# A change to a kernel

A Trainium2 kernel in raw Bass. Each change is traced through the code before it is run; then its result is given, and at the end why.

## The inputs

From the reference program:

~~~python
kernel_name = 'mk_adaln_ffn_d2_seqx_r4_7b3b1c'
~~~

The reference program's inputs, by name, type and shape:

~~~text
x: float32 [2, 1024, 256]
cond_64: float32 [2, 64]
mask_BxS_bf1: bool [2, 1024]
L0_cond_wt: float32 [8, 256]
L0_cond_wg: float32 [8, 64]
L0_cond_w_gate: float32 [8, 256, 128]
L0_cond_w_up: float32 [8, 256, 128]
L0_cond_w_down: float32 [8, 128, 256]
L0_cond_sw_gate: float32 [256, 256]
L0_cond_sw_up: float32 [256, 256]
L0_cond_sw_down: float32 [256, 256]
L0_ffn_router_w: float32 [8, 256]
L0_ffn_expert_gate: float32 [8, 256, 512]
L0_ffn_expert_up: float32 [8, 256, 512]
L0_ffn_expert_down: float32 [8, 512, 256]
L0_ffn_shared_gate: float32 [256, 512]
L0_ffn_shared_up: float32 [256, 512]
L0_ffn_shared_down: float32 [512, 256]
L1_cond_g_norm: float32 [256]
L1_cond_Wq: float32 [256, 1024]
L1_cond_Wkv: float32 [256, 128]
L1_cond_q_scale: float32 [64]
L1_cond_k_scale: float32 [64]
L1_cond_null_attn_bias: float32 [16]
L1_cond_w0: float32 [1, 256]
L1_cond_b0: float32 [256]
L1_cond_g0: float32 [256]
L1_cond_w1: float32 [256, 256]
L1_cond_b1: float32 [256]
L1_cond_g1: float32 [256]
L1_cond_w2: float32 [256, 16]
L1_cond_b2: float32 [16]
L1_cond_Wout: float32 [1024, 256]
L1_cond_g_out: float32 [256]
L1_ffn_Wr: float32 [256, 8]
L1_ffn_W1: float32 [8, 256, 1024]
L1_ffn_W2: float32 [8, 1024, 256]
~~~

## The kernel

This version passes the check below. Parts that the changes do not touch are left out, as marked.

~~~python
import numpy as np
import concourse.bass as bass
# ... lines 3 to 8 stand in the diff
U32 = mybir.dt.uint32
ALU = mybir.AluOpType
ACT = mybir.ActivationFunctionType
AX = mybir.AxisListType.X
P = 128
BATCH, SEQ, D = 2, 1024, 256
TOK = BATCH * SEQ
KT = D // P
NT = TOK // P
BLK = 512
NB = TOK // BLK
TPB = BLK // P
E = 8
HEADS, DH = 16, 64
NCH = HEADS * DH // P
NQ = SEQ // P
HG = 4
NHG = HEADS // HG
UNITS = NQ * NHG
# ... lines 28 to 31 left out
LROW = P - 1 + SEQ
PAR = {}
_at = 0
for _n, _w in (("w0", 2), ("b0", 2), ("g0", 2), ("b1", 2), ("g1", 2), ("gn", 2), ("go", 2), ("qs", 1),
               ("ks", 1), ("nk", 1), ("nab", 16), ("nv", 1), ("b2", 1)):
# ... lines 37 to 41 left out
MOE = [dict(mt=1, sh=2, pair=True, top=2), dict(mt=4, sh=4, pair=True, top=1),
       dict(mt=8, sh=0, pair=False, top=2)]
NBLK = [TOK * m["top"] // SB + E - 1 for m in MOE[:2]]
ETILES = (3, 2)
assert sum(ETILES) * P == CAP
SLOTS = [NBLK[0] * SB, NBLK[1] * SB, E * CAP]
NTAB = max(NBLK) + 1
# ... lines 49 to 55 stand in the diff
    blocks = NBLK[l] if l < 2 else E * len(ETILES)
    return NB * MOE[l]["sh"] + blocks * MOE[l]["mt"]
def build(nc, A):
    ctx = ExitStack()
    with ctx:
        def sb(name, shape, dt=F32):
            return ctx.enter_context(nc.sbuf_tensor(name, shape, dt))
        def sem(name):
            return ctx.enter_context(nc.semaphore(name))
        xT = sb("xT", [P, KT, TOK])
        cst = sb("cst", [P, C_END])
        par = sb("par", [P, PAR_END])
        wbuf = [sb(f"wbuf{i}", [P, 4096]) for i in range(2)]
        wsh = sb("wsh", [P, 3072])
# ... lines 70 to 82 stand in the diff
        bits = sb("bits", [P, BITS // 2 * STEP], I32)
        put_i = sb("put_i", [P, 2 * NT], U32)
        get_i = sb("get_i", [P, 2 * NT], U32)
        btab = sb("btab", [P, NTAB], I32)
        ps = ctx.enter_context(nc.psum_tensor("ps", [P, 8 * BLK], F32))
        def bank(i, n=BLK):
            return ps[:, i * BLK:i * BLK + n]
# ... lines 90 to 113 left out
        cmpb = sb("cmpb", [P, P], BF16)
        cmpc = sb("cmpc", [P, (STEP - 1) * P], BF16)
        stdc, rstd = [sm(928, 4), sm(1136, 4)], [sm(932, 4), sm(1140, 4)]
        qs8, knull, kn1, kn2 = sm(936, 1), sm(937, 2), sm(939, 1), sm(940, 1)
# ... lines 118 to 126 left out
        vsel = sm(1216, 2 * HEADS)
        pnull = sb("pnull", [P, BATCH * NQ * HEADS])
        yT = TA[:, 0:KT * TOK].rearrange("p (k t) -> p k t", k=KT)
        aT = TA[:, KT * TOK:2 * KT * TOK].rearrange("p (k t) -> p k t", k=KT)
# ... lines 131 to 137 left out
        zrow = PB[:, 6912:6912 + D]
        ablk = [TA[:, 12288:16384].rearrange("p (c t) -> p c t", c=NCH),
                PB[:, 4096:8192].rearrange("p (c t) -> p c t", c=NCH)]
# ... lines 141 to 145 left out
        lnb = [lout, wsh[:, 0:1024].rearrange("p (k t) -> p k t", k=KT)]
# ... lines 147 to 149 left out
        lrow = PB[0:HEADS, 5664:5664 + LROW]
        qraw = [wbuf[0][:, c * BLK:(c + 1) * BLK] for c in range(8)] + [wbuf[1][:, c * BLK:(c + 1) * BLK] for c in (0, 5, 6, 7)]
        qsq = [wbuf[1][:, (1 + i) * BLK:(2 + i) * BLK] for i in range(2)]
        qout = [wbuf[1][:, (3 + i) * BLK:(4 + i) * BLK] for i in range(2)]
        wqk = PB[:, 4096:4096 + KT * 9 * P].rearrange("p (k m) -> p k m", k=KT)
        wv = PB[:, 6400:6400 + KT * DH].rearrange("p (k m) -> p k m", k=KT)
        bsel = PB[0:18, 6528:6528 + 9 * P]
# ... lines 157 to 170 stand in the diff
                for l in range(3)]
        ys_d = [nc.dram_tensor(f"slots_out{l}", (SLOTS[l], D), F32, kind="Internal").ap() for l in range(3)]
        p_d = nc.dram_tensor("null_prob", (HEADS, TOK), F32, kind="Internal").ap()
        pr_d = nc.dram_tensor("null_share", (HEADS, TOK), F32, kind="Internal").ap()
        r_d = nc.dram_tensor("attn_rden", (HEADS, TOK), F32, kind="Internal").ap()
        const_in = sem("const_in")
        relw_in = sem("relw_in")
        wsh_in = sem("wsh_in")
        ln_src, ln_mean, ln_xc, ln_sq = sem("ln_src"), sem("ln_mean"), sem("ln_xc"), sem("ln_sq")
        ln_var, ln_std, ln_rstd, ln_bc, ln_out = (sem("ln_var"), sem("ln_std"), sem("ln_rstd"), sem("ln_bc"),
                                                  sem("ln_out"))
        silu_done, w1_done, w2_done, rows_done, rows_out = (sem("silu_done"), sem("w1_done"), sem("w2_done"),
                                                            sem("rows_done"), sem("rows_out"))
        logits_done, top_diff, top_exp = sem("logits_done"), sem("top_diff"), sem("top_exp")
        ge_ready, ge_count = sem("ge_ready"), sem("ge_count")
        tie_ready, tie_count = sem("tie_ready"), sem("tie_count")
        rank_ready, rank_count = sem("rank_ready"), sem("rank_count")
        score_done, rows_in, zeroed = sem("score_done"), sem("rows_in"), sem("zeroed")
        M = []
        for l in range(3):
# ... lines 191 to 195 left out
            M.append({n: sem(f"m{l}_{n}") for n in names})
        got_in = [sem(f"got_in{i}") for i in range(RING)]
        GOT = [16 * (NT // RING) * sum(m["top"] for m in MOE[:l]) for l in range(3)]
        dchain, cap_chain, att_chain = sem("dve_chain"), sem("cap_chain"), sem("att_chain")
        q_sqfree, q_tr, q_rnT = sem("q_sqfree"), sem("q_tr"), sem("q_rnT")
        pool_init = sem("pool_init")
        qkv_w_in, wout_in = sem("qkv_w_in"), sem("wout_in")
        q_mm, q_copied, q_sq, q_n2, q_std, q_rn, q_rb, q_norm = (
            sem("q_mm"), sem("q_copied"), sem("q_sq"), sem("q_n2"), sem("q_std"), sem("q_rn"), sem("q_rb"),
            sem("q_norm"))
        q_out = [sem("q_out0"), sem("q_out1")]
        v_mm, v_done, lrev_done = sem("v_mm"), sem("v_done"), sem("lrev_done")
        nk_sq, nk_mm, nk_std, nk_done = sem("nk_sq"), sem("nk_mm"), sem("nk_std"), sem("nk_done")
# ... lines 209 to 223 stand in the diff
        LN_REL, LN_QKV, LN_PROJ = 0, 4, 8
        def lane(i):
            return i % 2 if i < LN_QKV else 0
        class Blocks:
            def __init__(self, l):
                if l < 2:
                    self.nw = (4, 2)[l]
                    self.blocks = [dict(nt=SB // P, w=i, row=i * SB, fresh=True) for i in range(self.nw)]
                    self.turns, self.rest = divmod(NBLK[l], self.nw)
# ... lines 233 to 241 left out
        def wslot(l, w):
            return wbuf[w // 2][:, w % 2 * 2048:(w % 2 + 1) * 2048] if l == 0 else wbuf[w]
# ... lines 244 to 248 left out
        for qt in range(NQ):
            EV.append(_e)
            _e += NHG * 2 * len(groups(qt))
        EV_B = _e
        TR_B = 2 * EV_B
        def tr_index(u, h, g):
            qt, hg = divmod(u, NHG)
            n = len(groups(qt))
            return 2 * EV[qt] + (hg * HG + h) * n + g
        TB = (4, 5, 2, 3, 0, 1)
        def tr_bank(u, h, g):
            return TB[(h * len(groups(u // NHG)) + g) % len(TB)]
        def ev_engine(u, h, g):
            return (h * len(groups(u // NHG)) + g) % 2
        def ev_index(u, h, g):
            qt, hg = divmod(u, NHG)
            n = len(groups(qt))
            return EV[qt] + hg * 2 * n + (h * n + g) // 2
# ... lines 267 to 269 left out
        def _(sp):
            def zero_slots(l):
                n = SLOTS[l] // P
                sp.dma_start(xs_d[l][0:SLOTS[l], :].rearrange("(p n) d -> p n d", n=n),
                             zrow.unsqueeze(1).broadcast_to((P, n, D))).then_inc(zeroed, 16)
# ... lines 275 to 283 left out
            def shared_weights(l):
                sp.dma_start(wsh[:, 0:wcols(MOE[l]["sh"], True)], A[f"wsh{l}"]).then_inc(wsh_in, 16)
            def blocks(l):
                m, bl, src, mt, ss = M[l], BL[l], A[f"wexp{l}"], MOE[l]["mt"], NB * MOE[l]["sh"]
                ncol = wcols(mt, MOE[l]["pair"])
                def weights(it, k):
                    w = k % bl.n if l < 2 else bl.blocks[k]["w"]
                    if l < 2:
                        ex = sp.value_load(btab[0:1, bass.ds(it * bl.n + k, 1)], min_val=0, max_val=E - 1)
                    else:
                        ex = it * 2 + w
                    sp.dma_start(wslot(l, w)[:, 0:ncol], src[bass.ds(ex, 1)].rearrange("a p n -> (a p) n"))\
                      .then_inc(m[f"w{w}"], 16)
                def load(it, k):
                    b = bl.blocks[k]
                    sp.dma_start(rin[k % 2][:, 0:b["nt"], :],
                                 xs_d[l][bass.ds(it * bl.rows_turn + b["row"], b["nt"] * P), :]
# ... lines 301 to 323 left out
                if l < 2:
                    for k in range(2, bl.n):
                        step(first, k, k)
                    with sp.Fori(1, bl.turns) as it:
# ... lines 328 to 331 left out
                else:
# ... lines 333 to 335 left out
                    with sp.Fori(1, bl.turns) as it:
# ... lines 337 to 348 left out
                sp.dma_start(dst, src).then_inc(qkv_w_in, 16)
            sp.wait_ge(M[1]["acc"], NB)
            for h in range(HEADS):
                sp.dma_start(TA[:, h * SEQ:(h + 1) * SEQ],
                             bass.AP(l_d.tensor, h * LROW, [[1, P], [1, SEQ]])).then_inc(toep_in, 16)
            for b in range(NB):
# ... lines 355 to 370 stand in the diff
                for u in range(UNITS):
                    qt, hg = divmod(u, NHG)
                    if hg == 0 and 1 <= qt < NQ - 1:
                        sp.wait_ge(sim_done, (b * UNITS + qt * NHG) * HG)
                        load_q(qt + 1)
                    sp.wait_ge(o_copied, b * UNITS + u + 1)
                    sp.dma_start(o_d[:, hg * 2:hg * 2 + 2, bass.ds(b * SEQ + qt * P, P)], obuf[u % 2][:, :, :])\
                      .then_inc(o_out[u % 2], 16)
                    sp.dma_start(d_d[hg * HG:(hg + 1) * HG, bass.ds(b * SEQ + qt * P, P)],
                                 dbuf[u % 2][DH:DH + 1, :].rearrange("a (h q) -> a h q", h=HG))\
                      .then_inc(o_out[u % 2], 16)
                for i in range(2):
                    sp.wait_ge(o_out[i], (b + 1) * (UNITS * 16))
# ... lines 384 to 386 left out
            def load_scale(b):
                for par_ in range(2):
                    for j in range(2):
                        sp.dma_start(rden[j][par_ * 64:par_ * 64 + 64, :, :],
                                     bass.AP(r_d.tensor, (par_ + 8 * j) * TOK + b * BLK,
                                             [[0, 64], [2 * TOK, 4], [1, BLK]])).then_inc(scale_in, 16)
            sp.dma_start(dcmp, d_d.rearrange("h (a t) -> (h a) t", a=8)).then_inc(den_in, 16)
            sp.wait_ge(pn_cp, 1)
# ... lines 395 to 410 stand in the diff
                    load_ab(b)
                if b:
                    sp.wait_ge(ab_scaled, b)
                load_scale(b)
            sp.wait_ge(proj_mm, NB)
            blocks(2)
# ... lines 417 to 420 left out
        def _(pe):
            mm = nc.tensor.matmul
            def mean_pe(i, src):
                pe.wait_ge(ln_src, i + 1)
                for k in range(KT):
                    last = mm(bank(3 * lane(i)), meanm, src[:, k, :], start=(k == 0), stop=(k == KT - 1))
                last.then_inc(ln_mean, 1)
            def var_pe(i):
                pe.wait_ge(ln_sq, i + 1)
                for t in range(TPB):
                    for k in range(KT):
                        last = mm(bank(3 * lane(i) + 1)[:, t:t + 1], sq[lane(i)][:, k, t * P:(t + 1) * P], meanm[:, 0:1],
                                  start=(k == 0), stop=(k == KT - 1))
                last.then_inc(ln_var, 1)
            def spread_pe(i):
                pe.wait_ge(ln_rstd, i + 1)
                for t in range(TPB):
                    last = mm(bank(3 * lane(i) + 2)[:, t * P:(t + 1) * P],
                              rstd[lane(i)][:, t:t + 1].broadcast_to((P, P)), ident, start=True, stop=True)
                last.then_inc(ln_bc, 1)
            def relpos_pe(r):
                n = r // 4
                for b in range(2):
# ... lines 444 to 450 left out
                    elif n == 0:
                        pe.wait_ge(silu_done, b + 1)
                        for mt_ in range(KT):
                            for k in range(KT):
                                last = mm(bank(3 * b + 2 * mt_), w1sb[:, k * D + mt_ * P:k * D + (mt_ + 1) * P],
                                          louts[b][:, k, :], start=(k == 0), stop=(k == KT - 1))
                        last.then_inc(w1_done, 1)
                    else:
                        pe.wait_ge(silu_done, 2 + b + 1)
                        for k in range(KT):
                            last = mm(bank(3 * b + 1)[0:HEADS, :], w2sb[:, k * HEADS:(k + 1) * HEADS], louts[b][:, k, :],
# ... lines 462 to 467 left out
            def logits_pe(l, src):
                for t in range(NT):
                    o = bank(7)[:, t * E:(t + 1) * E]
                    for k in range(KT):
                        last = mm(o, src[:, k, t * P:(t + 1) * P], wrt[:, (l * KT + k) * E:(l * KT + k + 1) * E],
                                  start=(k == 0), stop=(k == KT - 1 and l > 0))
                    if l == 0:
                        b = t * P // SEQ
                        last = mm(o, cond[0:64, b:b + 1].broadcast_to((64, P)), wg[0:64, :], start=False, stop=True)
                last.then_inc(logits_done, 1)
            def ranks_pe(l, n):
                for i in range(2):
                    pe.wait_ge(rank_ready, n * 2 + i + 1)
                    mm(bank(7)[:, 0:P], ones_bf[:, :] if i == 0 else tri_bf[:, :], cmpb[:, :], start=True, stop=True)\
# ... lines 482 to 522 left out
            def blocks_pe(l):
# ... lines 524 to 563 left out
                base = NB * MOE[l]["sh"]
# ... lines 565 to 590 left out
            mm(bank(5)[:, 0:1], b64, kn1, start=True, stop=True).then_inc(nk_mm, 1)
# ... lines 592 to 603 left out
            def n2_mm(b, c):
                pe.wait_ge(q_sq, b * 9 + c + 1)
                for t in range(TPB):
                    o = bank(5)[:, (t * 9 + c) * 2:(t * 9 + c) * 2 + 2]
                    last = mm(o, qsq[c % 2][:, t * P:(t + 1) * P], sel2, start=True, stop=True)
                last.then_inc(q_n2 if c == 8 else q_sqfree, 1)
            def spread_norm(b, c):
# ... lines 611 to 615 left out
                mm(bank(6 + n % 2), bsel[:, c * P:(c + 1) * P], rnT, start=True, stop=True).then_inc(q_rb, 1)
# ... lines 617 to 621 left out
            for b in range(NB):
                pe.wait_ge(ln_out, LN_QKV + b + 1)
                nxt = LN_QKV + b + 1
                for c in range(9):
# ... lines 626 to 631 left out
                    for k in range(KT):
                        last = mm(bank(3 + n % 2), wqk[:, k, c * P:(c + 1) * P], (lrev if c == 8 else lnb[b % 2])[:, k, :],
# ... lines 634 to 654 left out
                for t in range(TPB):
                    for k in range(KT):
                        last = mm(bank(1)[:, t * DH:(t + 1) * DH], lrev[:, k, t * P:(t + 1) * P], wv[:, k, :],
# ... lines 658 to 663 left out
            pe.wait_ge(nk_done, 2)
            with pe.Fori(0, BATCH) as b:
                ub = b * UNITS
                def left(u, banks):
                    last = {}
                    for h in range(HG):
                        for g in range(len(groups(u // NHG))):
                            if tr_bank(u, h, g) in banks:
                                last[ev_engine(u, h, g)] = ev_index(u, h, g) + 1
                    for e in sorted(last):
                        pe.wait_ge(evac[e], b * EV_B + last[e])
# ... lines 675 to 684 stand in the diff
                        if u * HG + h >= 2:
# ... lines 686 to 697 stand in the diff
                for u in range(UNITS):
                    qt, hg = divmod(u, NHG)
                    n = 0
                    done = []
                    for h in range(HG):
                        pe.wait_ge(exp_done, (ub + u) * HG + h + 1)
                        for g, (k0, k1) in enumerate(groups(qt)):
# ... lines 705 to 707 left out
                            if n == 2:
                                pe.wait_ge(added, (ub + u + 1) * HG)
# ... lines 710 to 715 left out
                    if u + 1 < UNITS:
                        sims(u + 1)
                    for e in range(2):
                        pe.wait_ge(evac[e], b * EV_B + EV[qt] + (hg + 1) * 2 * len(groups(qt)))
                    if u >= 1:
                        pe.wait_ge(o_copied, ub + u)
                    for kt in range(qt + 1):
                        last = mm(bank(6)[0:DH + 1, :], vcur[:, (NQ - 1 - qt + kt) * (DH + 1):(NQ - qt + kt) * (DH + 1)],
                           probT[:, kt, :, :].rearrange("p h q -> p (h q)"), start=(kt == 0), stop=(kt == qt))
                    last.then_inc(av_done, 1)
            pe.wait_ge(pn_done, BATCH * UNITS)
            for b in range(BATCH):
                last = nc.tensor.transpose(bank(0)[:, b * P:(b + 1) * P], pnull[:, b * P:(b + 1) * P], ident)
            last.then_inc(pn_tr, 1)
            pe.wait_ge(wout_in, 16)
            for c in range(NCH):
                last = mm(bank(1)[0:HEADS, 0:D], vsel[:, HEADS - 2 - 2 * c:2 * HEADS - 2 - 2 * c], wout[:, c, :],
                          start=(c == 0), stop=(c == NCH - 1))
# ... lines 734 to 740 stand in the diff
                for k in range(KT):
                    o = bank(3 + 2 * (b % 2) + k)
                    mm(o, wnull[:, k * P:(k + 1) * P], prT[:, b * BLK:(b + 1) * BLK], start=True, stop=False)
                    for c in range(NCH):
                        last = mm(o, wout[:, c, k * P:(k + 1) * P], ablk[b % 2][:, c, :],
                                  start=False, stop=(c == NCH - 1))
# ... lines 747 to 757 left out
            with pe.Fori(0, BITS // 2) as i:
                pe.wait_ge(ge_ready, i + 1)
                mm(bank(7)[:, 0:(STEP - 1) * P], ones_bf[:, :], cmpc[:, :], start=True, stop=True).then_inc(ge_count, 1)
            for i in range(3):
                pe.wait_ge(tie_ready, i + 1)
                mm(bank(7)[:, 0:P], ones_bf[:, :] if i < 2 else tri_bf[:, :], cmpb[:, :], start=True, stop=True)\
# ... lines 764 to 768 left out
        def _(act):
# ... lines 770 to 779 left out
            def rows_act(l):
# ... lines 781 to 783 left out
                for t in range(NT):
                    act.wait_ge(m["rowt"], t // 2 + 1)
                    src = ps[:, (4 + t // 2 % 2) * BLK + (t % 2) * D:(4 + t // 2 % 2) * BLK + (t % 2) * D + D]
# ... lines 787 to 791 left out
            def moe_act(l):
# ... lines 793 to 808 left out
                with act.Fori(0, bl.turns) as it:
# ... lines 810 to 861 left out
            with act.Fori(0, BATCH) as b:
                ub = b * UNITS
                def exps(u):
                    qt, hg = divmod(u, NHG)
                    for h in range(HG):
                        act.wait_ge(added, (ub + u) * HG + h + 1)
                        fn(prob[h][:, 0:(qt + 1) * P], prob[h][:, 0:(qt + 1) * P], ACT.Exp,
                           bias=negm[:, (u % 2) * 4 + h:(u % 2) * 4 + h + 1]).then_inc(exp_done, 1)
                    act.wait_ge(dn_done, ub + u + 1)
                    fn(pnull[:, bass.ds(b * (NQ * HEADS) + (qt * HEADS + hg * HG), HG)], dn, ACT.Exp).then_inc(pn_done, 1)
                exps(0)
                for u in range(UNITS):
                    qt, hg = divmod(u, NHG)
                    for h in range(HG):
# ... lines 876 to 881 left out
                    if u + 1 < UNITS:
                        exps(u + 1)
            act.wait_ge(pn_tr, 1)
            fn(pnT, bank(0)[:, 0:BATCH * P], ACT.Copy).then_inc(pn_cp, 1)
            act.wait_ge(wn_mm, 1)
            fn(wnull, bank(1)[0:HEADS, 0:D], ACT.Copy).then_inc(wn_cp, 1)
# ... lines 888 to 897 left out
        def _(pool):
# ... lines 899 to 902 left out
            def put_rows(l):
# ... lines 904 to 908 left out
                for t in range(NT):
                    if l:
                        pool.wait_ge(m["rows"], t + 1)
                    for c in range(MOE[l]["top"]):
                        nc.gpsimd.indirect_dma_start(
                            out=xs_d[l][:, :], out_offset=bass.IndirectOffsetOnAxis(ap=put_i[:, c * NT + t:c * NT + t + 1], axis=0),
                            in_=rows[:, t, :], in_offset=None).then_inc(m["put"], 16)
            def store_blocks(l):
                m, bl = M[l], BL[l]
                pool.sem_inc(m["yfree"], 2)
                def store(it, k):
                    b = bl.blocks[k]
                    pool.wait_ge(m["yrow"], it * bl.n + k + 1)
                    nc.gpsimd.dma_start(ys_d[l][bass.ds(it * bl.rows_turn + b["row"], b["nt"] * P), :]
# ... lines 923 to 926 left out
                with pool.Fori(0, bl.turns) as it:
# ... lines 928 to 931 left out
            def get_rows(l):
                m = M[l]
                for t in range(NT):
                    if t >= RING:
                        pool.wait_ge(m["mixt"], t - RING + 1)
                    for c in range(MOE[l]["top"]):
                        nc.gpsimd.indirect_dma_start(
                            out=got[t % RING][c], out_offset=None, in_=ys_d[l][:, :],
                            in_offset=bass.IndirectOffsetOnAxis(ap=get_i[:, c * NT + t:c * NT + t + 1], axis=0))\
                            .then_inc(got_in[t % RING], 16)
            for l in range(2):
                put_rows(l)
                store_blocks(l)
                get_rows(l)
            for b in range(NB):
                pool.wait_ge(ln_out, LN_QKV + b + 1)
# ... lines 948 to 953 stand in the diff
        @block.vector
        def _(dve):
            v = nc.vector
            chain = [0]
            def link(ins):
                chain[0] += 1
                ins.then_inc(dchain, 1)
                dve.wait_ge(dchain, chain[0])
            def center_dve(i, src):
# ... lines 963 to 965 left out
                v.tensor_tensor(xc[lane(i)], src, bank(3 * lane(i)).unsqueeze(1).broadcast_to((P, KT, BLK)), ALU.subtract)\
# ... lines 967 to 981 left out
            def relpos_dve(r):
                n = r // 4
                for b in range(2):
                    i = LN_REL + 2 * n + b
                    if r < 0:
                        for k in range(KT):
                            last = v.tensor_scalar(lsrcs[b][:, k, :], posr[:, b * BLK:(b + 1) * BLK], pr("w0", k), pr("b0", k),
                                                   ALU.mult, ALU.add)
# ... lines 990 to 996 left out
                    elif n == 0:
                        dve.wait_ge(w1_done, b + 1)
                        for k in range(KT):
                            last = v.tensor_scalar(lsrcs[b][:, k, :], bank(3 * b + 2 * k), pr("b1", k), None, ALU.add)
                        last.then_inc(ln_src, 1)
                    else:
                        dve.wait_ge(w2_done, b + 1)
                        v.tensor_scalar(lrow[:, P - 1 + b * BLK:P - 1 + (b + 1) * BLK], bank(3 * b + 1)[0:HEADS, :],
                                        par[0:HEADS, PAR["b2"][0]:PAR["b2"][1]], None, ALU.add).then_inc(rows_done, 1)
# ... lines 1006 to 1008 left out
            def bt(x):
                return x.unsqueeze(2).broadcast_to((P, NT, E))
            def be(x):
                return x.unsqueeze(1).broadcast_to((P, NT, E))
# ... lines 1013 to 1018 left out
            def second(first, tmp):
                link(v.scalar_tensor_tensor(out=tmp, in0=first, scalar=NEG, in1=L, op0=ALU.mult, op1=ALU.add))
            def route(l):
# ... lines 1022 to 1028 left out
                if l == 0:
                    v.tensor_tensor(Zc, M2, M1, ALU.subtract).then_inc(top_diff, 1)
# ... lines 1031 to 1041 left out
                else:
                    v.tensor_tensor(t3(R4), L3, bt(M1), ALU.subtract).then_inc(top_diff, 1)
# ... lines 1044 to 1098 left out
            def slots(l):
                if l == 1:
                    v.tensor_copy(cmpb[:, :], R1).then_inc(rank_ready, 1)
                elif l == 0:
                    v.tensor_tensor(cmpb[:, :], R1, R2, ALU.add).then_inc(rank_ready, 1)
# ... lines 1104 to 1143 left out
            def shared_dve(l, acc):
                m, sh = M[l], MOE[l]["sh"]
                def add(n):
# ... lines 1147 to 1151 left out
                    else:
                        v.tensor_tensor(a, a, y, ALU.add).then_inc(m["yacc"], 1)
# ... lines 1154 to 1172 left out
            def blocks_dve(l):
                m, bl, mt, pair = M[l], BL[l], MOE[l]["mt"], MOE[l]["pair"]
                def turn(it, n0, s0, nblk):
# ... lines 1176 to 1182 left out
                    def give_out(k):
# ... lines 1184 to 1186 left out
                        if bl.blocks[k]["nt"] == 3:
                            v.tensor_copy(yrow[o][:, 2, :], bank(2, D))
                        v.tensor_copy(yrow[o][:, 0:2, :], ps[:, 4 * BLK:6 * BLK]
                                      .rearrange("p (t d) -> p t d", t=2)[:, :, 0:D]).then_inc(m["yrow"], 1)
# ... lines 1191 to 1202 left out
                base = NB * MOE[l]["sh"]
                with dve.Fori(0, bl.turns) as it:
                    turn(it, it * bl.n, it * (bl.n * mt) + base, bl.n)
                if bl.rest:
                    turn(bl.turns, bl.turns * bl.n, bl.turns * bl.n * mt + base, bl.rest)
            def mix_dve(l, acc):
                m, top = M[l], MOE[l]["top"]
                def add(b):
                    dve.wait_ge(m["mixt"], (b + 1) * TPB)
                    a = acc[:, :, b * BLK:(b + 1) * BLK]
                    v.tensor_tensor(a, a, ps[:, mix_bank(l, b) * BLK:(mix_bank(l, b) + 2) * BLK]
                                    .rearrange("p (k t) -> p k t", k=KT), ALU.add).then_inc(m["acc"], 1)
                for t in range(NT):
# ... lines 1216 to 1219 left out
                    else:
                        link(v.tensor_scalar(g[0], g[0], wts[:, t:t + 1], None, ALU.mult))
                        v.scalar_tensor_tensor(out=g[0], in0=g[1], scalar=wts[:, NT + t:NT + t + 1], in1=g[0],
                                               op0=ALU.mult, op1=ALU.add).then_inc(m["mixed"], 1)
                    if t % TPB == (1 if l else 0) and t >= TPB:
                        add(t // TPB - 1)
                    if l == 0 and t and t % 2 == 0:
                        relpos_dve(t // 2 - 1)
                add(NB - 1)
# ... lines 1229 to 1239 left out
            v.tensor_tensor(kn1, pr("nk"), pr("nk"), ALU.mult).then_inc(nk_sq, 1)
# ... lines 1241 to 1245 left out
            link(v.tensor_tensor(kn2, kn2, pr("nk"), ALU.mult))
            link(v.tensor_tensor(kn2, kn2, pr("ks"), ALU.mult))
            v.tensor_scalar(knull, sel2, kn2, None, ALU.mult).then_inc(nk_done, 1)
            link(v.memset(vsel, 0.0))
            v.tensor_scalar(vsel[:, HEADS - 2:HEADS], sel2, pr("nv"), None, ALU.mult).then_inc(nk_done, 1)
# ... lines 1251 to 1255 left out
                dve.sem_inc(ln_src, 1)
            ln_dve(LN_QKV, xT[:, :, 0:BLK], lnb[0], "gn")
            def normalise(b, c):
                n = b * 9 + c
                dve.wait_ge(q_rb, n + 1)
                if c < NCH:
# ... lines 1262 to 1268 stand in the diff
                                       in1=bank(6 + n % 2), op0=ALU.mult, op1=ALU.mult).then_inc(q_norm, 1)
            for b in range(NB):
                nxt = LN_QKV + b + 1
                for c in range(9):
                    if b:
                        normalise(b - 1, c)
# ... lines 1275 to 1287 left out
                for t in range(TPB):
                    tt = (b ^ 1) * TPB + t
                    o = vall[:, tt * (DH + 1):(tt + 1) * (DH + 1)]
                    v.tensor_scalar(o[:, 0:DH], bank(1)[:, t * DH:(t + 1) * DH], maskf[:, tt:tt + 1], None, ALU.mult)
                    last = v.tensor_copy(o[:, DH:DH + 1], maskf[:, tt:tt + 1])
# ... lines 1293 to 1297 left out
            with dve.Fori(0, BATCH) as b:
                ub = b * UNITS
                at_c = [0]
                def tick(ins):
                    at_c[0] += 1
                    ins.then_inc(att_chain, 1)
                def adds(u):
                    qt, hg = divmod(u, NHG)
                    nk = (qt + 1) * P
                    o4 = (u % 2) * 4
                    sn = sn2[:, o4:o4 + 4]
                    dve.wait_ge(null_mm, ub + u + 1)
                    dve.wait_ge(sim_done, (ub + u) * HG + 1)
                    tick(v.tensor_tensor(sn, bank(7)[:, 0:HG], pr("nab")[:, hg * HG:(hg + 1) * HG], ALU.add))
                    for h in range(HG):
                        off = (hg * HG + h) * SEQ
                        tick(v.tensor_tensor_reduce(out=prob[h][:, 0:nk], in0=ps[:, (h % 2) * 2 * BLK:(h % 2) * 2 * BLK + nk],
                                                    in1=TA[:, off:off + nk], scale=1.0, scalar=-3.0e38,
                                                    op0=ALU.add, op1=ALU.max, accum_out=mx[:, o4 + h:o4 + h + 1]))
                        dve.wait_ge(att_chain, b * ATT_LINKS + at_c[0])
                        if h + 1 < HG:
                            dve.wait_ge(sim_done, (ub + u) * HG + h + 2)
                        v.tensor_scalar(negm[:, o4 + h:o4 + h + 1], mx[:, o4 + h:o4 + h + 1], sn[:, h:h + 1], -1.0,
                                        ALU.max, ALU.mult).then_inc(added, 1)
                    dve.wait_ge(added, (ub + u + 1) * HG)
# ... lines 1323 to 1329 stand in the diff
                    qt, hg = divmod(u, NHG)
                    for h in range(HG):
                        for g, (k0, k1) in enumerate(groups(qt)):
                            if ev_engine(u, h, g) != 1:
                                continue
                            dve.wait_ge(tr_done, b * TR_B + tr_index(u, h, g) + 1)
                            v.tensor_copy(probT[:, k0:k1, h, :], bank(tr_bank(u, h, g))[:, 0:(k1 - k0) * P]
                                          .rearrange("p (k q) -> p k q", q=P)).then_inc(evac[1], 1)
                    if u + 1 < UNITS:
                        adds(u + 1)
                    dve.wait_ge(av_done, ub + u + 1)
                    if u >= 2:
                        dve.wait_ge(o_out[u % 2], b * (UNITS * 16) + (u // 2) * 32)
# ... lines 1343 to 1345 left out
                    for a in range(2):
                        v.tensor_copy(obuf[u % 2][a * 64:a * 64 + 64, :, :], src[0:DH, :, a, :])
                    v.tensor_copy(dbuf[u % 2][DH:DH + 1, :], bank(6)[DH:DH + 1, :]).then_inc(o_copied, 1)
                assert at_c[0] == ATT_LINKS
            dve.wait_ge(den_in, 32)
            link(v.tensor_tensor(dcmp, dcmp, pcmp, ALU.add))
            link(v.reciprocal(rcmp, dcmp))
            v.tensor_tensor(pcmp, pcmp, rcmp, ALU.mult).then_inc(rden_done, 1)
# ... lines 1354 to 1371 left out
_OUT = ("out_dram", (P, KT, TOK))
def kernel(**inp):
# ... lines 1374 to 1383 left out
    def expert(gate, up, down):
        parts = [flat(feat(gate))] + ([flat(feat(up))] if up is not None else [])
        parts.append(flat(down.reshape(-1, P, D).transpose(1, 0, 2)))
# ... lines 1387 to 1389 left out
    def rep(a):
        return _np.broadcast_to(a.reshape(1, -1), (P, a.size))
# ... lines 1392 to 1394 left out
    arr["xT"] = c(feat(g["x"].reshape(TOK, D).T))
    cst = _np.zeros((P, C_END), _np.float32)
    cst[:, C_ID:C_ID + P] = _np.eye(P)
    cst[:, C_MEAN:C_MEAN + P] = 1.0 / D
# ... lines 1399 to 1413 left out
    pieces = dict(w0=col(g["L1_cond_w0"][0]), b0=col(g["L1_cond_b0"]), g0=col(g["L1_cond_g0"]),
                  b1=col(g["L1_cond_b1"]), g1=col(g["L1_cond_g1"]), gn=col(g["L1_cond_g_norm"]),
                  go=col(g["L1_cond_g_out"]), qs=dup(g["L1_cond_q_scale"]), ks=dup(g["L1_cond_k_scale"]),
                  nk=dup(cond[0]), nab=rep(g["L1_cond_null_attn_bias"]), nv=dup(cond[1]), b2=b2)
# ... lines 1418 to 1424 left out
    two = _np.arange(STEP)[None, :] << _np.arange(BITS - 2, -1, -2)[:, None]
# ... lines 1426 to 1451 left out
~~~

## The check

Each version is built for the chip and then run in the instruction-level simulator with its race detector on. The run must end, and the outputs must be finite and agree with the reference within bounds. A version can fail by a data race, a semaphore race, a deadlock, NaN or inf, wrong values, a read of memory that it has not written, or a refusal by the build. The simulator fills memory that was never written with NaN and refuses most reads of bytes that still belong to an earlier tile. The race detector takes semaphore waits and drains, with what follows from them, as order. Queue order serves between TensorE's matmuls and transposes, except in the row-tile case below; on another engine it does not order a compute instruction's write after an earlier compute instruction's read, whatever the distance. It also counts as data races, when nothing orders them, two engines on one PSUM bank and 32-partition quadrant, reads included; two matmuls from different row tiles of one tiling mode into one bank and quadrant; and two Pool instructions in which different Q7 cores both read or both write the same 16 partitions, the cores being counted from each operand's start partition. A wait on an engine's compute instruction covers its earlier compute instructions. Most reads of SBUF or PSUM bytes last written under another tensor's name are refused, padding included.

## Change 1, to the kernel above

~~~diff
--- before.py
+++ after.py
@@ -3,6 +3,7 @@
 from concourse import mybir
 from contextlib import ExitStack
 F32 = mybir.dt.float32
+F32R = mybir.dt.float32r
 BF16 = mybir.dt.bfloat16
 I32 = mybir.dt.int32
 U8 = mybir.dt.uint8
@@ -49,7 +50,7 @@
 C_ID, C_MEAN, C_B64, C_TRI, C_SEL, C_WD, C_EPS = 0, 128, 256, 384, 512, 514, 522
 C_JT, C_KT, C_EB, C_TR = 523, 531, 531 + NTAB, 539 + NTAB
 C_END = C_TR + 2 * NT
-ATT_LINKS = UNITS * (HG + 1)
+ATT_LINKS = UNITS * (HG + 1) + 1
 def wcols(mt, pair):
     return (2 if pair else 1) * KT * mt * P + mt * D
 def steps_of(l):
@@ -70,13 +71,11 @@
         small = sb("small", [P, 2048])
         TA = sb("TA", [P, HEADS * SEQ])
         PB = sb("PB", [P, 8192])
-        kall = sb("kall", [P, TOK])
         vall = sb("vall", [P, NT * (DH + 1)])
-        kcur = sb("kcur", [P, SEQ])
+        kcur = [sb(f"kcur{i}", [P, SEQ], F32R) for i in range(2)]
         vcur = sb("vcur", [P, NQ * (DH + 1)])
-        qtile = [sb(f"qtile{i}", [P, NCH, P]) for i in range(2)]
+        qtile = [sb(f"qtile{i}", [P, HEADS, P], F32R) for i in range(2)]
         obuf = [sb(f"obuf{i}", [P, 2, P]) for i in range(2)]
-        dbuf = [sb(f"dbuf{i}", [DH + 1, HG * P]) for i in range(2)]
         ones_bf = sb("ones_bf", [P, P], BF16)
         tri_bf = sb("tri_bf", [P, P], BF16)
         mask8 = sb("mask8", [P, NT], U8)
@@ -157,14 +156,17 @@
         rnT = PB[0:18, 7680:7680 + BLK]
         prob = [PB[:, h * SEQ:(h + 1) * SEQ] for h in range(HG)]
         probT = PB[:, 4096:8192].rearrange("p (k h q) -> p k h q", k=NQ, h=HG)
+        qraw2 = [wbuf[1][:, i * 2048:(i + 1) * 2048].rearrange("p (h q) -> p h q", h=HEADS) for i in range(2)]
+        dbuf = [wsh[0:DH + 1, i * BLK:(i + 1) * BLK] for i in range(2)]
+        kall = wsh[:, 1024:3072]
         wout = wbuf[0][:, 0:NCH * D].rearrange("p (c m) -> p c m", c=NCH)
         rden = [wbuf[1][:, 0:2048].rearrange("p (c t) -> p c t", c=4), wbuf[1][:, 2048:4096].rearrange("p (c t) -> p c t", c=4)]
         dcmp, rcmp, pcmp = wsh[:, 0:256], wsh[:, 256:512], wsh[:, 512:768]
-        pnT = wsh[:, 768:1024]
-        wnull = wsh[0:HEADS, 1024:1024 + D]
+        pnT = wsh[:, 1280:1536]
+        wnull = wsh[0:HEADS, 1536:1536 + D]
         prT = TA[0:HEADS, 0:TOK]
         l_d = nc.dram_tensor("bias_rows", (HEADS, LROW), F32, kind="Internal").ap()
-        q_d = nc.dram_tensor("q_tiles", (P, NCH, TOK), F32, kind="Internal").ap()
+        q_d = nc.dram_tensor("q_tiles", (DH, HEADS, TOK), F32, kind="Internal").ap()
         o_d = nc.dram_tensor("attn_num", (P, NCH, TOK), F32, kind="Internal").ap()
         d_d = nc.dram_tensor("attn_den", (HEADS, TOK), F32, kind="Internal").ap()
         xs_d = [nc.dram_tensor(f"slots_in{l}", (SLOTS[l] + (2 * TOK if l == 2 else 0), D), F32, kind="Internal").ap()
@@ -209,15 +211,15 @@
         toep_in = sem("toep_in")
         kv_cur = sem("kv_cur")
         q_in = [sem("q_in0"), sem("q_in1")]
+        q_round, q_split = sem("q_round"), sem("q_split")
         null_mm, sim_done, added, dn_done = (sem("null_mm"), sem("sim_done"),
                                                         sem("added"), sem("dn_done"))
         exp_done, pn_done, tr_done = sem("exp_done"), sem("pn_done"), sem("tr_done")
         evac = [sem("evac_act"), sem("evac_dve")]
         av_done, o_copied = sem("av_done"), sem("o_copied")
         o_out, batch_stored = [sem("o_out0"), sem("o_out1")], sem("batch_stored")
-        pn_tr, pn_cp, pn_out, wn_mm, wn_cp, pr_in = (sem("pn_tr"), sem("pn_cp"), sem("pn_out"), sem("wn_mm"), sem("wn_cp"),
-                                                 sem("pr_in"))
-        den_in, rden_done, rden_out = sem("den_in"), sem("rden_done"), sem("rden_out")
+        pn_tr, pn_cp, den_out, wn_mm, wn_cp = sem("pn_tr"), sem("pn_cp"), sem("den_out"), sem("wn_mm"), sem("wn_cp")
+        den_in, rden_done = sem("den_in"), sem("rden_done")
         ab_in, scale_in = [sem("ab_in0"), sem("ab_in1")], sem("scale_in")
         ab_scaled, proj_mm, proj_cp = sem("ab_scaled"), sem("proj_mm"), sem("proj_cp")
         y_out = sem("y_out")
@@ -355,16 +357,19 @@
                 for c in range(NCH):
                     n = b * 9 + c
                     sp.wait_ge(q_norm, n + 1)
-                    sp.dma_start(q_d[:, c, b * BLK:(b + 1) * BLK], qout[c % 2]).then_inc(q_out[c % 2], 16)
+                    for a in range(2):
+                        sp.dma_start(q_d[:, 2 * c + a, b * BLK:(b + 1) * BLK], qout[c % 2][a * DH:(a + 1) * DH, :])\
+                          .then_inc(q_out[c % 2], 16)
             for i in range(2):
-                sp.wait_ge(q_out[i], 16 * NB * NCH // 2)
+                sp.wait_ge(q_out[i], 16 * NB * NCH)
             sp.wait_ge(q_norm, NB * 9)
             sp.dma_start(wout, A["wout"]).then_inc(wout_in, 16)
             sp.sem_inc(batch_stored, 1)
             with sp.Fori(0, BATCH) as b:
                 def load_q(qt):
-                    sp.dma_start(qtile[qt % 2][:, :, :], q_d[:, :, bass.ds(b * SEQ + qt * P, P)])\
-                      .then_inc(q_in[qt % 2], 16)
+                    for a in range(2):
+                        sp.dma_start(qraw2[qt % 2][a * DH:(a + 1) * DH, :, :], q_d[:, :, bass.ds(b * SEQ + qt * P, P)])\
+                          .then_inc(q_in[qt % 2], 16)
                 sp.wait_ge(kv_cur, b + 1)
                 load_q(0)
                 load_q(1)
@@ -395,16 +400,16 @@
             for b in range(BATCH):
                 for qt in range(NQ):
                     sp.dma_start(p_d[:, b * SEQ + qt * P:b * SEQ + (qt + 1) * P],
-                                 pnT[qt * HEADS:(qt + 1) * HEADS, b * P:(b + 1) * P]).then_inc(pn_out, 16)
-            sp.wait_ge(pn_out, 16 * BATCH * NQ)
+                                 pnT[qt * HEADS:(qt + 1) * HEADS, b * P:(b + 1) * P]).then_inc(den_out, 16)
+            sp.wait_ge(den_out, 16 * BATCH * NQ)
             sp.dma_start(pcmp, p_d.rearrange("h (a t) -> (h a) t", a=8)).then_inc(den_in, 16)
             load_ab(0)
             load_ab(1)
             sp.wait_ge(rden_done, 1)
-            sp.dma_start(r_d.rearrange("h (a t) -> (h a) t", a=8), rcmp).then_inc(rden_out, 16)
-            sp.dma_start(pr_d.rearrange("h (a t) -> (h a) t", a=8), pcmp).then_inc(rden_out, 16)
-            sp.wait_ge(rden_out, 32)
-            sp.dma_start(prT, pr_d).then_inc(pr_in, 16)
+            sp.dma_start(r_d.rearrange("h (a t) -> (h a) t", a=8), rcmp).then_inc(den_out, 16)
+            sp.dma_start(pr_d.rearrange("h (a t) -> (h a) t", a=8), pcmp).then_inc(den_out, 16)
+            sp.wait_ge(den_out, 16 * (BATCH * NQ + 2))
+            sp.dma_start(prT, pr_d).then_inc(den_in, 16)
             for b in range(NB):
                 if b >= 2:
                     sp.wait_ge(proj_mm, b - 1)
@@ -675,10 +680,9 @@
                 def sims(u):
                     qt, hg = divmod(u, NHG)
                     nk = (qt + 1) * P
-                    if hg == 0:
-                        pe.wait_ge(q_in[qt % 2], (b * (NQ // 2) + qt // 2 + 1) * 16)
-                    for c in range(2):
-                        last = mm(bank(7)[:, 2 * c:2 * c + 2], qtile[qt % 2][:, hg * 2 + c, :], knull,
+                    pe.wait_ge(q_split, ub + u + 1)
+                    for h in range(HG):
+                        last = mm(bank(7)[:, h:h + 1], qraw2[qt % 2][0:DH, hg * HG + h, :], knull[0:DH, 0:1],
                                   start=True, stop=True)
                     last.then_inc(null_mm, 1)
                     for h in range(HG):
@@ -686,12 +690,12 @@
                             pe.wait_ge(added, (ub + u) * HG + h - 1)
                         if h < 2 and u:
                             left(u - 1, (2 * h, 2 * h + 1))
-                        base = (h % 2) * 64
                         for f in range(0, nk, BLK):
                             w = min(BLK, nk - f)
-                            last = mm(ps[:, (h % 2) * 2 * BLK + f:(h % 2) * 2 * BLK + f + w],
-                                      qtile[qt % 2][base:base + 64, hg * 2 + h // 2, :], kcur[base:base + 64, SEQ - nk + f:SEQ - nk + f + w],
-                                      start=True, stop=True)
+                            for i in range(2):
+                                last = mm(ps[:, (h % 2) * 2 * BLK + f:(h % 2) * 2 * BLK + f + w],
+                                          qtile[qt % 2][:, hg * HG + h, :], kcur[i][:, SEQ - nk + f:SEQ - nk + f + w],
+                                          start=(i == 0), stop=(i == 1))
                         last.then_inc(sim_done, 1)
                 pe.wait_ge(kv_cur, b + 1)
                 sims(0)
@@ -734,7 +738,7 @@
             last.then_inc(wn_mm, 1)
             pe.wait_ge(pn_cp, 1)
             pe.wait_ge(wn_cp, 1)
-            pe.wait_ge(pr_in, 16)
+            pe.wait_ge(den_in, 48)
             for b in range(NB):
                 pe.wait_ge(ab_scaled, b + 1)
                 prev = LN_PROJ + b - 1
@@ -948,6 +952,25 @@
                 if b:
                     pool.wait_ge(v_mm, b)
                 nc.gpsimd.tensor_copy(lrev, lnb[b % 2][:, :, ::-1]).then_inc(lrev_done, 1)
+            pool.wait_ge(nk_done, 2)
+            zeros = vsel[:, 0:1].unsqueeze(2).broadcast_to((P, HG, P))
+            with pool.Fori(0, BATCH) as b:
+                pool.wait_ge(kv_cur, b + 1)
+                for u in range(UNITS):
+                    qt, hg = divmod(u, NHG)
+                    heads = slice(hg * HG, (hg + 1) * HG)
+                    if hg == 0:
+                        pool.wait_ge(q_in[qt % 2], (b * (NQ // 2) + qt // 2 + 1) * 32)
+                        if qt >= 2:
+                            pool.wait_ge(sim_done, (b * UNITS + (qt - 1) * NHG) * HG)
+                    raw = qraw2[qt % 2][:, heads, :]
+                    if u:
+                        pool.wait_ge(q_split, b * UNITS + u)
+                    nc.gpsimd.tensor_tensor(qtile[qt % 2][:, heads, :], raw, zeros, ALU.add).then_inc(q_round, 1)
+                    pool.wait_ge(q_round, b * UNITS + u + 1)
+                    lo = qtile[qt % 2][DH:P, heads, :]
+                    nc.gpsimd.tensor_tensor(lo, qraw2[qt % 2][DH:P, heads, :], lo.bitcast(F32), ALU.subtract)\
+                        .then_inc(q_split, 1)
             put_rows(2)
             store_blocks(2)
             get_rows(2)
@@ -1262,7 +1285,7 @@
                     dst = qout[c % 2]
                     w = b * (NCH // 2) + c // 2
                     if w:
-                        dve.wait_ge(q_out[c % 2], 16 * w)
+                        dve.wait_ge(q_out[c % 2], 32 * w)
                 else:
                     dst = kall[:, (b ^ 1) * BLK:((b ^ 1) + 1) * BLK]
                 v.scalar_tensor_tensor(out=dst, in0=qraw[n % len(qraw)], scalar=(qs8 if c < NCH else pr("ks")),
@@ -1323,7 +1346,10 @@
                     if u:
                         dve.wait_ge(pn_done, ub + u)
                     v.tensor_tensor(dn, sn, negm[:, o4:o4 + 4], ALU.add).then_inc(dn_done, 1)
-                v.tensor_copy(kcur[:, :], kall[:, bass.ds(b * SEQ, SEQ)])
+                keys = kall[:, bass.ds(b * SEQ, SEQ)]
+                tick(v.tensor_copy(kcur[0][:, :], keys))
+                dve.wait_ge(att_chain, b * ATT_LINKS + 1)
+                v.tensor_tensor(kcur[1][:, :], keys, kcur[0][:, :].bitcast(F32), ALU.subtract)
                 v.tensor_copy(vcur[:, :], vall[:, bass.ds(b * (NQ * (DH + 1)), NQ * (DH + 1))]).then_inc(kv_cur, 1)
                 adds(0)
                 for u in range(UNITS):
~~~

### Trace

1. Hunks in order.
   - `F32R` is added.
   - `ATT_LINKS` becomes `UNITS * (HG + 1) + 1`.
   - The tensors `kall` and `dbuf` go; `kcur` becomes two F32R tensors; `qtile` becomes [P, 16, 128] F32R.
   - Views: `qraw2` over all of wbuf[1], `dbuf` on wsh columns 0:1024, `kall` on wsh 1024:3072, `pnT` on 1280:1536, `wnull` on 1536:1792. `q_d` becomes (64, 16, TOK).
   - `q_round` and `q_split` are added; `pn_out`, `pr_in` and `rden_out` fold into `den_out` and `den_in`.
   - SP: the q stores and loads are each split in two.
   - PE: null matmuls per head, and two F32R matmuls per score piece.
   - Pool: a new splitting loop.
   - DVE: the q_out wait is doubled, and there is a two-part key copy.

2. Space and semaphores. Per partition: kall -8192 bytes, kcur +4096, qtile +8192, dbuf -4096, a net of 0. Semaphores: nine names become seven, plus two new, net 0.

3. q stores. Chunk c holds heads 2c and 2c+1 in its halves, and the new code writes `q_d[:, 2 * c + a, ...]` from `qout[c % 2][a * DH:(a + 1) * DH, :]`. The old score for head 4hg+h read chunk 2hg+h//2, half h%2, which is the same head. Each chunk raises 32. For b=1, c=2, w=5, so DVE waits for 160, the five earlier chunks of that slot. In all there are 16 chunks per slot, 512, and `16 * NB * NCH` is 512.

4. q loads. Does `qraw2` overwrite live QKV data in wbuf[1] (qraw, qsq, qout)? SP issues after `kv_cur`, raised by DVE after its last normalise, which waited on `q_rb`. PE reads qsq before the matmul that raises `q_rb`, and SP itself waited for all qout stores. That is ordered. In the loop, at qt=1 SP waits `sim_done` 16 and then loads qt=2 into slot 0. The sims of units 0..3 are done then, hence their null matmuls and, through `q_split`, Pool's reads. At b=1, `kv_cur` 2 follows DVE's wait on the last `av_done` of batch 0.

5. q_in counts. Two loads of 16 per tile, four tiles per slot and batch. Pool at b=0, qt=0 waits 32; at qt=6, 128; at b=1, qt=1 it waits (4+0+1)*32 = 160. These are full totals, so no partial completion of two DMAs can satisfy them early. PE lost its own q_in wait; `pe.wait_ge(q_split, ub + u + 1)` carries it through Pool.

6. Pool loop. Instruction one writes all 128 partitions of qtile; instruction two starts at partition 64, so its cores differ from those of the first there. The Trainium skill (GPSIMD engine) says consecutive Pool instructions are no barrier between cores. The waits are `q_round` b*32+u+1 between the two, and `q_split` b*32+u before the next unit. At u=0 of b=1 that wait is skipped, but kv_cur 2 follows av_done, PE's sims and q_split 32. In the first trip the earlier `lrev` copy starts at partition 0 and touches other bytes. After the loop `put_rows(2)` waits on `m["rows"]`, far downstream.

7. Is qtile overwritten while PE reads it? At qt=2 Pool waits `sim_done` (1*4)*4 = 16, all sims of qt=0. At qt=7 it waits 96, the sims through qt=5, the previous user of slot 1. At hg 1..3 other heads are written, so no overlap arises with the running group.

8. The zeros operand. `vsel[:, 0:1]` is memset and linked; only columns 14:16 are rewritten, before the second `nk_done`, which Pool awaits. The shape [P,1,1] broadcasts to [P,4,128]. Pool touches SBUF only. The second instruction's output and in1 are the same elements, position for position, which is in-place rather than shifted.

9. Arithmetic. qtile holds the rounded q in partitions 0:64 and the remainder in 64:128. The old code read `kcur[base:base + 64]` for odd heads too, so the key is present in both halves. A 128-row product with kcur[0] then kcur[1] gives (hi+lo)·(khi+klo). The flags `start=(i == 0), stop=(i == 1)` accumulate in one bank per f piece, with the pair adjacent, so no second group opens between them. Operands are F32R on both sides and output is F32. The Trainium skill does not say how F32R rounds; the remainders bound that loss whatever the width kept.

10. Null scores. Four matmuls of K=64, N=1 go to bank 7 columns 0..3, each with start=True. Clearing bits leaves the earlier columns' data, and nothing accumulates. `knull[0:DH, 0:1]` is the first sel2 column, the one that served the lower half. All start at row 0, so row tiles do not differ. DVE's bank 7 read of unit u precedes `added`, hence exp_done, which PE awaits before sims(u+1).

11. DVE keys. `tick` on the first copy makes at_c 1; the wait is b*161+1, and each unit adds 5, so 32*5+1 = 161 meets the assert. kcur[1] reads kcur[0] after that wait. kv_cur sits on the later vcur copy and covers both. In batch 1 the rewrite follows the last av_done, which follows all sims.

12. wsh aliasing. kall is written from b=1 on, when layer 1's shared weights are finished (M[1] acc). lnb[1] occupies only 0:1024. Where `lrev` sits is in left-out lines. dbuf is first written after av_done, past the last reads of lnb[1] by Pool and PE. dcmp is loaded over dbuf after SP waits for both o_out totals. pnT and wnull overlay kall, whose last read is at the start of batch 1, before ACT's pn_tr wait can pass. All are views of wsh, so the name stays the same.

13. Merged semaphores. `den_out` reaches 256, is waited, then 288. `den_in` reaches 32 for DVE; the third increment is issued only after `rden_done`, so 32 is unambiguous, and PE waits 48. rden over qraw2 is loaded after that too.

14. Cycles. Sims of qt+1 run during unit 4qt+3; SP loaded that tile at unit 4qt (tiles 0 and 1 up front), and Pool then needs only earlier sims. No cycle forms.

15. Weighing. The riskiest access is the second Pool subtraction at partition 64, closed by `pool.wait_ge(q_round, b * UNITS + u + 1)` and the following `q_split` wait. The remaining doubts are F32R acceptance by the builder and the unseen views in wsh. No printed line leads to a failure, so the forecast is that the version passes.

Verdict before the run: it passes the check (chance of passing: 80 in 100).

### Result

The version passed the check.

## Why change 1 passed

A near version failed with a data race:

~~~text
RaceCondition: Serialization hazard (Pool instruction with Q7 core 0 reading SBUF partitions 64-79 then Pool instruction with Q7 core 4 reading SBUF partitions 64-79): the earlier instruction is Pool instruction #148 and engine Pool is only synchronized with Pool instructions through #147 when the current instruction issues; two Q7 cores both reading, or both writing, the same 16 SBUF partitions at the same time can corrupt data and hang the Pool engine (seen on trn2 hardware). Make the Pool engine wait for the earlier instruction's completion before it issues the current one.
Earlier instruction:
[cut]
~~~

From that version to this one:

~~~diff
--- before.py
+++ after.py
@@ -163,6 +163,6 @@
         rden = [wbuf[1][:, 0:2048].rearrange("p (c t) -> p c t", c=4), wbuf[1][:, 2048:4096].rearrange("p (c t) -> p c t", c=4)]
         dcmp, rcmp, pcmp = wsh[:, 0:256], wsh[:, 256:512], wsh[:, 512:768]
-        pnT = wsh[:, 768:1024]
-        wnull = wsh[0:HEADS, 1024:1024 + D]
+        pnT = wsh[:, 1280:1536]
+        wnull = wsh[0:HEADS, 1536:1536 + D]
         prT = TA[0:HEADS, 0:TOK]
         l_d = nc.dram_tensor("bias_rows", (HEADS, LROW), F32, kind="Internal").ap()
@@ -965,4 +965,6 @@
                             pool.wait_ge(sim_done, (b * UNITS + (qt - 1) * NHG) * HG)
                     raw = qraw2[qt % 2][:, heads, :]
+                    if u:
+                        pool.wait_ge(q_split, b * UNITS + u)
                     nc.gpsimd.tensor_tensor(qtile[qt % 2][:, heads, :], raw, zeros, ALU.add).then_inc(q_round, 1)
                     pool.wait_ge(q_round, b * UNITS + u + 1)
~~~

The delicate place is Pool's new pair of instructions. The subtraction's operands start at partition 64 (`qtile[qt % 2][DH:P, heads, :]`), and the message counts Q7 cores from the operand's start, so core 0 reads partitions 64-79. The next unit's addition starts at partition 0, so core 4 reads those same partitions. The rule, stated in the check and the message, is that two Pool instructions whose different cores both read or both write the same 16 partitions need a wait or an explicit drain between them.

Inside a unit, `pool.wait_ge(q_round, b * UNITS + u + 1)` gives that wait. Between units it is

`if u: pool.wait_ge(q_split, b * UNITS + u)`

The near version lacked these lines. Its message names an earlier instruction with core 0 on 64-79 and a later one with core 4, and says Pool was synchronized only through #147 when #148 was the earlier one. That fits one unit's subtraction as #148, after the addition #147 that the `q_round` wait covers, followed by the next unit's addition. The added wait is the only Pool line in the repair. The other hunk moves `pnT` and `wnull`, taking `pnT` off the columns of `dbuf[1]`; no printed Pool instruction touches them, and the message does not concern them. That the heads or slots differ does not help, because the rule counts partitions.

At u = 0 of the second batch the line is skipped. `pool.wait_ge(kv_cur, b + 1)` covers it: DVE raises it after `av_done`, which follows PE's `q_split` waits.

On a chip. No chip run of this version is shown, and a pass in the simulator leaves that open.

The trace in hindsight. The forecast was right, and step 6 decided it: it named the differing cores, the wait inside a unit, the wait between units and the skipped wait at u = 0 of the second batch. Step 15 chose the same access as the riskiest. 

The result settles, for the build and the simulator, the F32R doubt of steps 9 and 15: the operands were accepted and the values agreed. It also settles step 12's doubt about `lrev`, whose view is left out. Step 6's remark on `put_rows(2)` and step 12's on layer 1's shared weights rest partly on left-out lines.

To carry over. When Pool compute instructions with different start partitions follow one another, count the Q7 cores from each operand's start and find a wait or an explicit drain between every pair in which different cores both read or both write the same 16 partitions, including the last of one loop trip and the first of the next, even where the columns differ.
